# A change to a kernel

A Trainium2 kernel in Tile for eight cores. Each change is traced through the code before it is run; then its result is given, and at the end why.

## The inputs

From the reference program:

~~~python
kernel_name = 'mk_conv_seq_d2_conv_nchw512_ab2378'
~~~

The reference program's inputs, by name, type and shape, before any split over the cores:

~~~text
x: bfloat16 [8, 512, 32, 32]
L0_conv_norm_w: bfloat16 [512]
L0_conv_norm_b: bfloat16 [512]
L0_conv_qkv_w: bfloat16 [1536, 512]
L0_conv_qkv_b: bfloat16 [1536]
L0_conv_proj_w: bfloat16 [512, 512]
L0_conv_proj_b: bfloat16 [512]
L1_conv_gn_w: bfloat16 [512]
L1_conv_gn_b: bfloat16 [512]
L1_conv_proj_w: bfloat16 [1536, 512]
L1_conv_proj_b: bfloat16 [1536]
L1_conv_out_w: bfloat16 [512, 512]
L1_conv_out_b: bfloat16 [512]
~~~

## The kernel

This version passes the check below.

~~~python
import contextlib
from concourse import bass, mybir
from concourse.libnrt import PhysicalAddress, get_dma_mask_from_physical, logical_to_physical_core_id
from concourse.masks import make_identity
BF = mybir.dt.bfloat16
F32 = mybir.dt.float32
ALU = mybir.AluOpType
ACT = mybir.ActivationFunctionType
ET = mybir.EngineType
EPS = 1e-5
SCALE = 0.125
DEN_MIN, DEN_MAX = 1e-20, 1e20
XT = 8
def input_shard_spec():
    return {}
def kernel(tc, ins, outs):
    nc = tc.nc
    PE, DVE, POOL, SCA, SP = nc.tensor, nc.vector, nc.gpsimd, nc.scalar, nc.sync
    x_in = ins["x"].rearrange("b (k p) h w -> p b k (h w)", p=128)
    out_v = outs[0].rearrange("r (k p) h w -> p r k (h w)", p=128)
    with contextlib.ExitStack() as stack:
        const = stack.enter_context(tc.sbuf_pool(name="const", bufs=1))
        wts = stack.enter_context(tc.sbuf_pool(name="wts", bufs=1))
        act = stack.enter_context(tc.sbuf_pool(name="act", bufs=1))
        pp = stack.enter_context(tc.sbuf_pool(name="pp", bufs=8))
        sm = stack.enter_context(tc.sbuf_pool(name="sm", bufs=3))
        psS = stack.enter_context(tc.psum_pool(name="psS", bufs=2))
        psO = stack.enter_context(tc.psum_pool(name="psO", bufs=1))
        psM = stack.enter_context(tc.psum_pool(name="psM", bufs=2))
        manual = stack.enter_context(contextlib.ExitStack())
        manual.enter_context(tc.manual_schedule(engines={ET.PE, ET.Pool}))
        def m_tile():
            return psM.tile([128, 512], F32, name="ps_m", tag="m")
        obank = [psO.tile([128, 256], F32, name=f"obank{i}") for i in range(2)]
        def s_tile():
            return psS.tile([128, 2, 512], F32, name="ps_s", tag="s")
        ident = const.tile([128, 128], BF, name="ident")
        make_identity(nc, ident[:])
        warm = const.tile([128, 1], F32, name="warm")
        DVE.memset(warm[:], 0.0)
        SCA.activation(warm[:], warm[:], ACT.Exp)
        xs = [act.tile([128, 1024], BF, name=f"xs{k}") for k in range(4)]
        for arm in tc.SwitchCoreId([ET.SP], n=512):
            for k in range(4):
                SP.dma_start(out=xs[k][:], in_=x_in[:, arm.logical % 8, k, :])
        WT = {}
        def load_w(L):
            wq = ins["L0_conv_qkv_w"] if L == 0 else ins["L1_conv_proj_w"]
            wp = ins["L0_conv_proj_w"] if L == 0 else ins["L1_conv_out_w"]
            for s in (1, 0, 2):
                t = WT[L, s] = wts.tile([128, 4, 512], BF, name=f"WT{L}_{s}")
                if L == 0:
                    SP.dma_start_transpose(out=t[:], in_=wq[s * 512:(s + 1) * 512])
                else:
                    for h in range(8):
                        SP.dma_start_transpose(out=t[:, :, h * 64:(h + 1) * 64], in_=wq[h * 192 + s * 64:h * 192 + s * 64 + 64])
            t = wts.tile([128, 4, 512], BF, name=f"WT{L}_3")
            SP.dma_start_transpose(out=t[:], in_=wp[:, :])
            WT[L, 3] = t
        def wsl(L, s, k, o, n=1):
            return WT[L, s][:, k, o * 128:(o + n) * 128]
        vec = const.tile([48, 128], BF, name="vec")
        def rows(name):
            return ins[name].rearrange("(t p) -> t p", p=128)
        SCA.dma_start(out=vec[0:4], in_=rows("L0_conv_norm_w"))
        SCA.dma_start(out=vec[4:8], in_=rows("L0_conv_norm_b"))
        SCA.dma_start(out=vec[8:20], in_=rows("L0_conv_qkv_b"))
        SCA.dma_start(out=vec[20:24], in_=rows("L0_conv_proj_b"))
        load_w(0)
        load_w(1)
        POOL.dma_start(out=vec[24:28], in_=rows("L1_conv_gn_w"))
        POOL.dma_start(out=vec[28:32], in_=rows("L1_conv_gn_b"))
        pb = ins["L1_conv_proj_b"].rearrange("(t two s d) -> s t two d", two=2, s=3, d=64)
        for s in range(3):
            POOL.dma_start(out=vec[32 + 4 * s:36 + 4 * s].rearrange("t (two d) -> t two d", two=2), in_=pb[s])
        POOL.dma_start(out=vec[44:48], in_=rows("L1_conv_out_b"))
        def group_matrix(name, val):
            g = const.tile([128, 128], F32, name=name)
            POOL.memset(g[:], val)
            gv = g[:].rearrange("p (g e) -> p g e", e=16)
            POOL.affine_select(out=gv, in_=gv, compare_op=ALU.is_ge, fill=0.0, base=0,
                               pattern=[[-16, 8], [0, 16]], channel_multiplier=1)
            POOL.affine_select(out=gv, in_=gv, compare_op=ALU.is_ge, fill=0.0, base=15,
                               pattern=[[16, 8], [0, 16]], channel_multiplier=-1)
            return g
        G = group_matrix("G", 1.0 / 16.0)
        GS = group_matrix("GS", 1.0 / 16384.0)
        G34 = group_matrix("G34", 0.75 / 16.0)
        ones = const.tile([128, 1], BF, name="ones")
        POOL.memset(ones[:], 1.0)
        mhalf = const.tile([128, 4], F32, name="mhalf")
        POOL.memset(mhalf[:], -0.5)
        wz = const.tile([128, 512], BF, name="wz")
        DVE.memset(wz[:], 0.0)
        def pe_warm(n):
            ps = s_tile()
            for i in range(n):
                PE.matmul(ps[:, i % 2, :], wz[:, 0:128], wz[:], start=True, stop=True)
        vecT = const.tile([128, 48], F32, name="vecT")
        vecB = const.tile([128, 48], BF, name="vecB")
        biasT, biasB, bprime = {}, {}, {}
        for L in range(2):
            biasT[L] = const.tile([128, 12], F32, name=f"biasT{L}")
            biasB[L] = const.tile([128, 4], BF, name=f"biasB{L}")
            bprime[L] = const.tile([128, 4], F32, name=f"bprime{L}")
        def bias_block(L, ss):
            vo = 24 * L
            ps = m_tile()
            for s in ss:
                for o in range(4):
                    for k in range(4):
                        PE.matmul(ps[:, s * 4 + o:s * 4 + o + 1], wsl(L, s, k, o),
                                  vecB[:, vo + 4 + k:vo + 5 + k], start=(k == 0), stop=(k == 3))
            for s in ss:
                sl = slice(s * 4, s * 4 + 4)
                DVE.tensor_tensor(out=biasT[L][:, sl], in0=ps[:, sl], in1=vecT[:, vo + 8 + s * 4:vo + 12 + s * 4], op=ALU.add)
                if s == 2:
                    DVE.tensor_copy(out=biasB[L][:], in_=biasT[L][:, 8:12])
        def bprime_block(L):
            ps = m_tile()
            for o in range(4):
                for k in range(4):
                    PE.matmul(ps[:, o:o + 1], wsl(L, 3, k, o), biasB[L][:, k:k + 1],
                              start=(k == 0), stop=(k == 3))
            DVE.tensor_tensor(out=bprime[L][:], in0=ps[:, 0:4], in1=vecT[:, 24 * L + 20:24 * L + 24], op=ALU.add)
        def gn_scale(L, ps):
            gs = sm.tile([128, 4, 2], F32, name=f"gs{L}", tag="gs", bufs=1)
            DVE.tensor_copy(out=gs[:], in_=ps)
            va = sm.tile([128, 4], F32, name=f"va{L}", tag="va", bufs=1)
            DVE.tensor_tensor(out=va[:], in0=gs[:, :, 0], in1=gs[:, :, 0], op=ALU.mult)
            DVE.scalar_tensor_tensor(out=va[:], in0=gs[:, :, 1], scalar=EPS, in1=va[:], op0=ALU.add, op1=ALU.subtract)
            rs = sm.tile([128, 4], F32, name=f"rs{L}", tag="rs", bufs=1)
            POOL.tensor_tensor(out=rs[:], in0=va[:], in1=mhalf[:], op=ALU.pow)
            a = sm.tile([128, 4], F32, name=f"ga{L}", tag="ga", bufs=1)
            DVE.tensor_tensor(out=a[:], in0=rs[:], in1=vecT[:, 24 * L:24 * L + 4], op=ALU.mult)
            return gs, a
        def gn_apply(L, src, gs, a):
            hs = [act.tile([128, 1024], BF, name=f"h{L}_{k}", tag=f"h{k}") for k in range(4)]
            nb = sm.tile([128, 4], F32, name=f"nb{L}", tag="nb", bufs=1)
            DVE.scalar_tensor_tensor(out=nb[:], in0=gs[:, :, 0], scalar=-1.0, in1=a[:], op0=ALU.mult, op1=ALU.mult)
            for half in range(2):
                sl = slice(half * 512, half * 512 + 512)
                for k in range(4):
                    if half == 0 and k == 2:
                        SCA.activation(hs[k][:, sl], src[k][:, sl], ACT.Identity, bias=nb[:, k:k + 1], scale=a[:, k:k + 1])
                    else:
                        DVE.tensor_scalar(out=hs[k][:, sl], in0=src[k][:, sl], scalar1=gs[:, k, 0:1],
                                          scalar2=a[:, k:k + 1], op0=ALU.subtract, op1=ALU.mult)
            return hs
        den = act.tile([128, 2, 16, 4], F32, name="den")
        y1 = [act.tile([128, 1024], BF, name=f"y1_{k}") for k in range(4)]
        sqj = act.tile([128, 1024], BF, name="sqj")
        mv = sm.tile([128, 4, 2], F32, name="mv", tag="mv", bufs=1)
        m2 = sm.tile([128, 4], F32, name="m2", tag="m2", bufs=1)
        for k in (0, 2, 3):
            st = sm.tile([128, 2, 6], F32, name=f"st{k}", tag=f"st{k}", bufs=1)
            for half in range(2):
                DVE.bn_stats(out=st[:, half, :], in_=xs[k][:, half * 512:(half + 1) * 512])
            DVE.bn_aggr(out=mv[:, k, :], in_=st[:].rearrange("p a b -> p (a b)"))
        SCA.activation(sqj[:], xs[1][:], ACT.Copy, scale=1.0 / 1024.0, accum_out=mv[:, 1, 0:1])
        SCA.activation(sqj[:], xs[1][:], ACT.Square, scale=1.0 / 32.0, accum_out=mv[:, 1, 1:2])
        DVE.tensor_tensor(out=m2[:], in0=mv[:, :, 0], in1=mv[:, :, 0], op=ALU.mult)
        DVE.memset(m2[:, 1:2], 0.0)
        pe_warm(20)
        ps = m_tile()
        pvec = ps[:].bitcast(BF)[:, 0:48]
        PE.transpose(pvec, vec[:], ident[0:48, 0:48])
        DVE.tensor_copy(out=vecT[:], in_=pvec)
        DVE.tensor_copy(out=vecB[:], in_=pvec)
        psg = m_tile()
        psgv = psg[:, 0:8].rearrange("p (k c) -> p k c", c=2)
        PE.matmul(psgv, G[:], mv[:], start=True, stop=False, skip_group_check=True)
        PE.matmul(psgv[:, :, 1], G[:], m2[:], start=False, stop=True, skip_group_check=True)
        gs0, a0 = gn_scale(0, psgv)
        pe_warm(8)
        bias_block(0, (1, 0))
        st1 = [sm.tile([128, 3, 6], F32, name=f"st1_{k}", tag=f"st1_{k}", bufs=1) for k in range(4)]
        lastsum = sm.tile([128, 4, 2], F32, name="lastsum", tag="lastsum", bufs=1)
        ps1 = {}
        def gn1_partial():
            mv1 = sm.tile([128, 4, 2], F32, name="mv1", tag="mv1", bufs=1)
            for k in range(4):
                DVE.bn_aggr(out=mv1[:, k, :], in_=st1[k][:].rearrange("p a b -> p (a b)"))
            m21 = sm.tile([128, 4], F32, name="m21", tag="m21", bufs=1)
            DVE.tensor_tensor(out=m21[:], in0=mv1[:, :, 0], in1=mv1[:, :, 0], op=ALU.mult)
            DVE.tensor_tensor(out=mv1[:, :, 1], in0=m21[:], in1=mv1[:, :, 1], op=ALU.add)
            ps1[0] = m_tile()[:, 0:8].rearrange("p (k c) -> p k c", c=2)
            PE.matmul(ps1[0], G34[:], mv1[:], start=True, stop=False)
        exact = {}
        def layer(L, h, order, plan, emit_out, resid):
            vo = 24 * L
            qT = [act.tile([128, 1024], BF, name=f"qT{L}_{p}", tag=f"qT{p}") for p in range(4)]
            kT = [act.tile([128, 1024], BF, name=f"kT{L}_{p}", tag=f"kT{p}") for p in range(4)]
            V = {}
            for jp in range(4):
                for hh in range(2):
                    V[jp, hh] = act.tile([128, 2, 4, 64], BF, name=f"V{L}_{jp}_{hh}", tag=f"V{jp}_{hh}")
            def qk(s, p, half, eng="dve"):
                ps = m_tile()
                for k in range(4):
                    PE.matmul(ps[:], wsl(L, s, k, p), h[k][:, half * 512:(half + 1) * 512],
                              start=(k == 0), stop=(k == 3))
                dst = (qT if s == 0 else kT)[p][:, half * 512:(half + 1) * 512]
                bias = biasT[L][:, s * 4 + p:s * 4 + p + 1]
                if eng == "act":
                    SCA.activation(dst, ps[:], ACT.Identity, bias=bias)
                else:
                    DVE.tensor_scalar(out=dst, in0=ps[:], scalar1=bias, scalar2=None, op0=ALU.add)
            def vb(jp, hh, eng="dve"):
                ps = m_tile()[:].rearrange("p (j c) -> p j c", j=2)
                for j2 in range(2):
                    jt = jp * 2 + j2
                    for k in range(4):
                        PE.matmul(ps[:, j2, :], h[k][:, jt * 128:(jt + 1) * 128], wsl(L, 2, k, 2 * hh, 2),
                                  start=(k == 0), stop=(k == 3))
                (SCA.copy if eng == "act" else DVE.tensor_copy)(out=V[jp, hh][:], in_=ps.rearrange("p j (h d) -> p j h d", d=64))
            OT = {}
            for iq in range(4):
                OT[iq] = act.tile([128, 4, 256], BF, name=f"OT{L}_{iq}", tag=f"OT{iq}")
            def s_step(p, iq, jp):
                ps = s_tile()
                for j2 in range(2):
                    jt = jp * 2 + j2
                    for c in range(2):
                        for hd in range(2):
                            r = slice(hd * 64, hd * 64 + 64)
                            PE.matmul(ps[c * 64:c * 64 + 64, hd, j2 * 256:(j2 + 1) * 256],
                                      kT[p][r, jt * 128 + c * 64:jt * 128 + c * 64 + 64],
                                      qT[p][r, iq * 256:(iq + 1) * 256], start=True, stop=True)
                P = pp.tile([128, 2, 2, 256], BF, name="P", tag="P")
                SCA.activation(P[:].rearrange("p a b c -> p (a b c)"), ps[:].rearrange("p a b -> p (a b)"),
                               ACT.Exp, scale=SCALE)
                return P
            otiles, asum, tsum, rexp = {}, {}, {}, {}
            def fl(t):
                return t[:].rearrange("p a b c -> p (a b c)")
            def presum(u, jp, P, Pprev):
                if u == 15:
                    return
                if jp == 1:
                    a = sm.tile([128, 2, 2, 256], BF, name="a01", tag="a01", bufs=2)
                    (POOL if L == 0 or u < 9 else DVE).tensor_tensor(out=fl(a), in0=fl(Pprev), in1=fl(P), op=ALU.add)
                    asum[u] = [a]
                elif jp == 3:
                    b = sm.tile([128, 2, 2, 256], BF, name="a23", tag="a23", bufs=2)
                    DVE.tensor_tensor(out=fl(b), in0=fl(Pprev), in1=fl(P), op=ALU.add)
                    if u < 9:
                        a = asum[u][0]
                        DVE.tensor_tensor(out=fl(a), in0=fl(a), in1=fl(b), op=ALU.add)
                    else:
                        asum[u].append(b)
            def av_step(u, p, iq, jp, P):
                if jp == 0:
                    otiles[u] = (obank[0][:], obank[1][:])
                o = otiles[u]
                for j2 in range(2):
                    for half in range(2):
                        for hd in range(2):
                            hg = 2 * p + hd
                            r = slice(half * 64, half * 64 + 64)
                            PE.matmul(o[half][hd * 64:hd * 64 + 64], V[jp, hg // 4][r, j2, hg % 4, :],
                                      P[r, hd, j2, :], start=(jp == 0 and j2 == 0), stop=(jp == 3 and j2 == 1),
                                      skip_group_check=True)
                if jp == 3:
                    t = sm.tile([128, 256], F32, name="t", tag="t")
                    DVE.tensor_copy(out=t[:], in_=o[0])
                    DVE.tensor_tensor(out=t[:], in0=o[1], in1=t[:], op=ALU.add)
                    tsum[u] = t
            def den_finish(u, ps):
                ri = sm.tile([128, 4], F32, name="ri", tag="ri")
                DVE.reciprocal(out=ri[:], in_=ps[:, 0:4])
                rb = sm.tile([128, 2, 2, 64], BF, name="rb", tag="rb")
                (POOL if u < (15 if L == 0 else 9) else DVE).tensor_copy(
                    out=rb[:], in_=ri[:].rearrange("p (h t) -> p t h", h=2).unsqueeze(3).broadcast_to([128, 2, 2, 64]))
                DVE.tensor_copy(out=den[:, L, u, :], in_=ps[:, 0:4])
                rexp[u] = rb
            def den_block(u):
                ps = m_tile()
                parts = [(a, j2) for a in asum.pop(u) for j2 in range(2)]
                for hd in range(2):
                    for it in range(2):
                        for i, (a, j2) in enumerate(parts):
                            PE.matmul(ps[:, hd * 2 + it:hd * 2 + it + 1], a[:, hd, j2, it * 128:(it + 1) * 128], ones[:],
                                      start=(i == 0), stop=(i == len(parts) - 1))
                den_finish(u, ps)
            dlast = []
            def den_direct(jp, P):
                if jp == 0:
                    dlast.append(m_tile())
                ps = dlast[0]
                for j2 in range(2):
                    for hd in range(2):
                        for it in range(2):
                            g = hd * 2 + it
                            PE.matmul(ps[:, g:g + 1], P[:, hd, j2, it * 128:(it + 1) * 128], ones[:],
                                      start=(jp == 0 and j2 == 0 and g == 0), stop=(jp == 3 and j2 == 1 and g == 3),
                                      skip_group_check=True)
                if jp == 3:
                    den_finish(15, ps)
            def norm_block(u, p, iq):
                pv = m_tile()[:].bitcast(BF)[:, 0:256].rearrange("p (t c) -> p t c", t=2)
                rb = rexp.pop(u)
                for it in range(2):
                    PE.transpose(pv[:, it, :], rb[:, it].rearrange("p h d -> p (h d)"), ident[:])
                DVE.tensor_tensor(out=OT[iq][:, p, :], in0=pv.rearrange("p t c -> p (t c)"), in1=tsum.pop(u)[:], op=ALU.mult)
            def proj(iq, o2, ps=None, ks=range(4)):
                if ps is None:
                    ps = m_tile()[:].rearrange("p (o t) -> p o t", o=2)
                res = resid(iq, o2)
                if res is not None and 0 in ks:
                    for oo in range(2):
                        PE.matmul(ps[:, oo, :], ident[:], res[oo], start=(oo == 0), stop=False, skip_group_check=True)
                for k in ks:
                    for oo in range(2):
                        PE.matmul(ps[:, oo, :], wsl(L, 3, k, o2 * 2 + oo), OT[iq][:, k, :],
                                  start=(res is None and k == 0 and oo == 0), stop=(k == 3 and oo == 1), skip_group_check=True)
                if 3 not in ks:
                    return
                for oo in range(2):
                    o = o2 * 2 + oo
                    emit_out(iq, o, ps[:, oo, :], bprime[L][:, o:o + 1])
            if L == 1:
                exact.update(qT=qT, kT=kT, V=V, OT=OT)
            env = dict(qk=qk, vb=vb, proj=proj, bprime=lambda: bprime_block(L), bias=lambda ss: bias_block(L, ss))
            fill = plan(env)
            qk(1, 0, 0, "dve")
            qk(0, 0, 0, "act")
            qk(1, 0, 1, "dve")
            steps = [(u, p, iq, jp) for u, (p, iq) in enumerate(order) for jp in range(4)]
            N = len(steps)
            def add(n, f, *a, front=False):
                fl_ = fill.setdefault(n, [])
                fl_.insert(0 if front else len(fl_), lambda: f(*a))
            for u in range(15):
                add(4 * u + 7, den_block, u, front=True)
                if u < 14:
                    add(4 * u + 9, norm_block, u, *order[u], front=True)
            Ps = {}
            av_at = {}
            for m in range(N):
                av_at.setdefault(m + (4 if m % 4 == 0 else 3), []).append(m)
            for n in range(N + 3):
                if n < N:
                    u, p, iq, jp = steps[n]
                    Ps[n] = s_step(p, iq, jp)
                    if jp == 1:
                        presum(u, jp, Ps[n], Ps[n - 1])
                for f in fill.get(n, []):
                    f()
                for m in av_at.get(n, []):
                    u, p, iq, jp = steps[m]
                    av_step(u, p, iq, jp, Ps[m])
                    if jp == 3:
                        presum(u, jp, Ps[m], Ps[m - 1])
                    if m == 59 and L == 0:
                        proj(2, 0)
                    if u == 15 and jp == 2:
                        for j in range(3):
                            den_direct(j, Ps[60 + j])
                        norm_block(14, *order[14])
            den_direct(3, Ps[63])
            if L == 0:
                proj(2, 1)
            p3 = [s_tile()[:, 0, :].rearrange("p (o t) -> p o t", o=2) for o2 in range(2)]
            proj(3, 0, p3[0], (0, 1, 2))
            if L == 1:
                proj(3, 1, p3[1], (0, 1, 2))
            norm_block(15, *order[15])
            proj(3, 0, p3[0], (3,))
            proj(3, 1, p3[1], (3,) if L == 1 else range(4))
        def mk(env, L):
            fill = {}
            def at(n, f, *a):
                fill.setdefault(n, []).append(lambda: f(*a))
            qk, vb, proj = env["qk"], env["vb"], env["proj"]
            T = [(0, vb, 0, 0), (1, vb, 1, 0), (2, vb, 2, 0), (3, vb, 3, 0), (5, qk, 0, 0, 1, "act"), (7, qk, 1, 1, 0),
                 (9, qk, 0, 1, 0, "act"), (11, env["bias"], (2,)), (11, qk, 1, 1, 1), (13, vb, 0, 1), (15, qk, 0, 1, 1),
                 (17, vb, 1, 1, "act"), (19, qk, 1, 2, 0), (19, env["bprime"]), (21, qk, 0, 2, 0, "act"),
                 (23, qk, 1, 2, 1), (25, vb, 2, 1, "act"), (27, vb, 3, 1), (29, qk, 1, 3, 0, "act"), (31, qk, 0, 3, 0),
                 (33, qk, 1, 3, 1, "act"), (39, qk, 0, 2, 1), (43, qk, 0, 3, 1)]
            if L == 0:
                T += [(47, proj, 0, 0), (49, proj, 0, 1), (55, proj, 1, 0), (57, proj, 1, 1)]
            else:
                T += [(n + o2, proj, iq, o2) for iq, n in ((0, 46), (1, 54), (2, 62)) for o2 in range(2)]
            for n, f, *a in T:
                at(n, f, *a)
            return fill, at
        order = [(0, i) for i in range(4)] + [(1, i) for i in range(4)] + \
                [(2, 0), (3, 0), (2, 1), (3, 1), (2, 2), (3, 2), (2, 3), (3, 3)]
        deferred = []
        def resid_of(src, first):
            return lambda iq, o2: [src[2 + oo][:, iq * 256:(iq + 1) * 256] for oo in range(2)] if iq >= first and o2 else None
        def out0(iq, o, ps, bias):
            sl = slice(iq * 256, (iq + 1) * 256)
            if iq < 3:
                if iq == 2 and o >= 2:
                    SCA.activation(y1[o][:, sl], ps, ACT.Identity, bias=bias)
                else:
                    DVE.scalar_tensor_tensor(out=y1[o][:, sl], in0=ps, scalar=bias, in1=xs[o][:, sl], op0=ALU.add, op1=ALU.add)
                deferred.append(lambda: DVE.bn_stats(out=st1[o][:, iq, :], in_=y1[o][:, sl]))
            elif o >= 2:
                SCA.activation(y1[o][:, sl], ps, ACT.Identity, bias=bias, accum_out=lastsum[:, o, 0:1])
                SCA.activation(sqj[:, 0:256], ps, ACT.Square, bias=bias, accum_out=lastsum[:, o, 1:2])
            else:
                DVE.scalar_tensor_tensor(out=y1[o][:, sl], in0=ps, scalar=bias, in1=xs[o][:, sl], op0=ALU.add, op1=ALU.add,
                                         accum_out=lastsum[:, o, 0:1])
                DVE.scalar_tensor_tensor(out=sqj[:, 256:512], in0=y1[o][:, sl], scalar=0.0, in1=y1[o][:, sl], op0=ALU.add,
                                         op1=ALU.mult, accum_out=lastsum[:, o, 1:2])
        h0 = gn_apply(0, xs, gs0, a0)
        layer(0, h0, order, lambda env: mk(env, 0)[0], out0, resid_of(xs, 2))
        pe_warm(4)
        for f in deferred:
            f()
        gn1_partial()
        bias_block(1, (1, 0))
        PE.matmul(ps1[0], GS[:], lastsum[:], start=False, stop=True)
        gs1, a1 = gn_scale(1, ps1[0])
        pe_warm(9)
        h1 = gn_apply(1, y1, gs1, a1)
        yo_t = [act.tile([128, 1024 + XT * (iq == 3)], BF, name=f"yo{iq}") for iq in range(4)]
        yo = [t[:, 0:1024].rearrange("p (k t) -> p k t", k=4) for t in yo_t]
        every = []
        for c in range(4):
            every.append(act.tile([128, 8, 1024 + XT * (c == 3)], BF, name=f"every{c}"))
        POOL.memset(every[3][:, :, 1024:1024 + XT], 1.0)
        POOL.memset(yo_t[3][:, 1024:1024 + XT], 1.0)
        def out1(iq, o, ps, bias):
            if iq == 3 and o >= 2:
                SCA.activation(yo[iq][:, o, :], ps, ACT.Identity, bias=bias)
            else:
                DVE.scalar_tensor_tensor(out=yo[iq][:, o, :], in0=ps, scalar=bias, in1=y1[o][:, iq * 256:(iq + 1) * 256],
                                         op0=ALU.add, op1=ALU.add)
        layer(1, h1, order, lambda env: mk(env, 1)[0], out1, resid_of(y1, 3))
        dflat = den[:].rearrange("p a b c -> p (a b c)")
        okt = sm.tile([128, 128], BF, name="okt", tag="okt", bufs=1)
        for i, sl in enumerate((slice(0, 124), slice(124, 128))):
            DVE.tensor_scalar(out=okt[:, sl], in0=dflat[:, sl], scalar1=DEN_MAX, scalar2=None, op0=ALU.is_le)
            DVE.scalar_tensor_tensor(out=okt[:, sl], in0=dflat[:, sl], scalar=DEN_MIN, in1=okt[:, sl], op0=ALU.is_ge, op1=ALU.mult)
            DVE.tensor_reduce(out=yo_t[3][:, 1024 + i:1025 + i], in_=okt[:, sl], axis=mybir.AxisListType.X, op=ALU.min)
        groups = [[[1, 4], [5, 2], [6, 3, 7]], [[1, 4], [5, 2], [6, 3, 7]], [[1, 4], [5, 2], [6, 3], [7]], [[1], [4], [5], [2], [6], [3], [7]]]
        sem_of, nsem = {}, 0
        for c in range(4):
            for g in groups[c]:
                for r in g:
                    sem_of[c, r] = nsem
                nsem += 1
        with tc.collective(replica_groups=[list(range(8))], shared_outs=[e[:] for e in every], sems=nsem) as cc:
            for arm in tc.SwitchCoreId([ET.Pool, ET.SP], n=512):
                r = arm.logical % 8
                base = arm.logical - r
                ph = [logical_to_physical_core_id(base + i, arm.node_id_4, trn_type="TRN2") for i in range(8)]
                masks = [get_dma_mask_from_physical(ph[i], ph[0]) for i in range(8)]
                dst = PhysicalAddress.from_phys(ph[0], node_id=arm.node_id_4)
                for c in range(4):
                    sl = slice(c * 256, (c + 1) * 256)
                    if r != 0:
                        cc.remote_dma(every[c][:, r, :], yo_t[c][:], remote_sem=cc.sems[sem_of[c, r]], pid=dst.pnc,
                                      routing_id=dst.rid, dma_engine_mask=masks[r])
                        continue
                    if c == 0:
                        cc.wait_entry_barrier(synchronizes=[e[:] for e in every])
                    SP.dma_start(out=out_v[:, 0, :, sl], in_=yo[c])
                    for g in groups[c]:
                        cc.wait_inc(cc.sems[sem_of[c, g[0]]], sum(bin(masks[i]).count("1") for i in g),
                                    acquire=[every[c][:, i, :] for i in g])
                        for i in g:
                            SP.dma_start(out=out_v[:, i, :, sl], in_=every[c][:, i, 0:1024].rearrange("p (k t) -> p k t", k=4))
        okall = sm.tile([128, 9], F32, name="okall", tag="okall", bufs=1)
        DVE.tensor_tensor(out=okall[:, 0:8], in0=every[3][:, :, 1024], in1=every[3][:, :, 1025], op=ALU.mult)
        DVE.tensor_tensor(out=okall[:, 8:9], in0=yo_t[3][:, 1024:1025], in1=yo_t[3][:, 1025:1026], op=ALU.mult)
        bad = sm.tile([128, 1], BF, name="bad", tag="bad", bufs=1)
        bads = sm.tile([128, 1], F32, name="bads", tag="bads", bufs=1)
        DVE.tensor_reduce(out=bads[:], in_=okall[:], axis=mybir.AxisListType.X, op=ALU.min)
        DVE.tensor_scalar(out=bad[:], in0=bads[:], scalar1=1.0, scalar2=None, op0=ALU.not_equal)
        psb = m_tile()
        PE.matmul(psb[0:1, 0:1], bad[:], ones[:], start=True, stop=True)
        badi = sm.tile([1, 1], mybir.dt.int32, name="badi", tag="badi", bufs=1)
        DVE.tensor_copy(out=badi[:], in_=psb[0:1, 0:1])
        flag = nc.values_load(badi[0:1, 0:1], min_val=0, max_val=128)
        def exact_layer(L, src, emit):
            qT, kT, V, OT = exact["qT"], exact["kT"], exact["V"], exact["OT"]
            mv = sm.tile([128, 4, 2], F32, name="xmv", tag="mv", bufs=1)
            m2 = sm.tile([128, 4], F32, name="xm2", tag="m2", bufs=1)
            for k in range(4):
                st = sm.tile([128, 2, 6], F32, name=f"xst{k}", tag="st0", bufs=1)
                for half in range(2):
                    DVE.bn_stats(out=st[:, half, :], in_=src[k][:, half * 512:(half + 1) * 512])
                DVE.bn_aggr(out=mv[:, k, :], in_=st[:].rearrange("p a b -> p (a b)"))
            DVE.tensor_tensor(out=m2[:], in0=mv[:, :, 0], in1=mv[:, :, 0], op=ALU.mult)
            DVE.tensor_tensor(out=mv[:, :, 1], in0=mv[:, :, 1], in1=m2[:], op=ALU.add)
            psg = m_tile()[:, 0:8].rearrange("p (k c) -> p k c", c=2)
            PE.matmul(psg, G[:], mv[:], start=True, stop=True)
            gs, a = gn_scale(L, psg)
            h = gn_apply(L, src, gs, a)
            for s, dsts in ((0, qT), (1, kT)):
                for p in range(4):
                    for half in range(2):
                        sl = slice(half * 512, half * 512 + 512)
                        ps = m_tile()
                        for k in range(4):
                            PE.matmul(ps[:], wsl(L, s, k, p), h[k][:, sl], start=(k == 0), stop=(k == 3))
                        DVE.tensor_scalar(out=dsts[p][:, sl], in0=ps[:], scalar1=biasT[L][:, s * 4 + p:s * 4 + p + 1],
                                          scalar2=None, op0=ALU.add)
            for jt in range(8):
                ps = m_tile()
                for k in range(4):
                    PE.matmul(ps[:], h[k][:, jt * 128:(jt + 1) * 128], wsl(L, 2, k, 0, 4), start=(k == 0), stop=(k == 3))
                for hh in range(2):
                    DVE.tensor_copy(out=V[jt // 2, hh][:, jt % 2],
                                    in_=ps[:, hh * 256:(hh + 1) * 256].rearrange("p (h d) -> p h d", d=64))
            for hg in range(8):
                p, r = hg // 2, slice(hg % 2 * 64, hg % 2 * 64 + 64)
                for it in range(8):
                    ps = s_tile()
                    for half in range(2):
                        PE.matmul(ps[:, half, :], qT[p][r, it * 128:(it + 1) * 128], kT[p][r, half * 512:(half + 1) * 512],
                                  start=True, stop=True)
                    pf = ps[:].rearrange("p a b -> p (a b)")
                    nm = sm.tile([128, 1], F32, name="nm", tag="nm")
                    rl = sm.tile([128, 1], F32, name="rl", tag="rl")
                    DVE.reduce_max(out=nm[:], in_=pf, axis=mybir.AxisListType.X)
                    DVE.tensor_scalar(out=nm[:], in0=nm[:], scalar1=-SCALE, scalar2=None, op0=ALU.mult)
                    P = pp.tile([128, 2, 2, 256], BF, name="P", tag="P")
                    Pf = P[:].rearrange("p a b c -> p (a b c)")
                    SCA.activation(Pf, pf, ACT.Exp, scale=SCALE, bias=nm[:], accum_out=rl[:])
                    DVE.reciprocal(out=rl[:], in_=rl[:])
                    DVE.tensor_scalar(out=Pf, in0=Pf, scalar1=rl[:], scalar2=None, op0=ALU.mult)
                    pt = m_tile()[:].bitcast(BF)
                    for jt in range(8):
                        PE.transpose(pt[:, jt * 128:(jt + 1) * 128], Pf[:, jt * 128:(jt + 1) * 128], ident[:])
                    PT = pp.tile([128, 2, 2, 256], BF, name="PT", tag="P")
                    PTf = PT[:].rearrange("p a b c -> p (a b c)")
                    DVE.tensor_copy(out=PTf, in_=pt)
                    po = m_tile()[r, 0:128]
                    for jt in range(8):
                        PE.matmul(po, V[jt // 2, hg // 4][:, jt % 2, hg % 4, :], PTf[:, jt * 128:(jt + 1) * 128],
                                  start=(jt == 0), stop=(jt == 7))
                    DVE.tensor_copy(out=OT[it // 2][r, p, it % 2 * 128:it % 2 * 128 + 128], in_=po)
            for iq in range(4):
                for o in range(4):
                    ps = m_tile()[:, 0:256]
                    for k in range(4):
                        PE.matmul(ps, wsl(L, 3, k, o), OT[iq][:, k, :], start=(k == 0), stop=(k == 3))
                    DVE.scalar_tensor_tensor(out=emit(iq, o), in0=ps, scalar=bprime[L][:, o:o + 1],
                                             in1=src[o][:, iq * 256:(iq + 1) * 256], op0=ALU.add, op1=ALU.add)
        with tc.If(flag > 0, preferred_fallthrough_block=False):
            with tc.For_i(0, 8, 1) as b:
                for k in range(4):
                    SP.dma_start(out=xs[k][:], in_=x_in[:, bass.ds(b, 1), k, :].rearrange("p b t -> p (b t)"))
                exact_layer(0, xs, lambda iq, o: y1[o][:, iq * 256:(iq + 1) * 256])
                exact_layer(1, y1, lambda iq, o: yo[iq][:, o, :])
                for c in range(4):
                    SP.dma_start(out=out_v[:, bass.ds(b, 1), :, c * 256:(c + 1) * 256].rearrange("p b k t -> p (b k) t"), in_=yo[c])
~~~

## The check

Each version is built for the chip and then run in the instruction-level simulator with its race detector on. The run must end, and the outputs must be finite and agree with the reference within bounds. A version can fail by a data race, a semaphore race, a deadlock, NaN or inf, wrong values, a read of memory that it has not written, or a refusal by the build. The simulator fills memory that was never written with NaN and refuses most reads of bytes that still belong to an earlier tile. Tile gives a tile its slot at its first write; tiles of one tag take their slots in the order in which the code first writes them, while other ready work may be reordered; a deadlock over slots is found when the kernel is built. The race detector takes semaphore waits and drains, with what follows from them, as order. Queue order serves between TensorE's matmuls and transposes, except in the row-tile case below; on another engine it does not order a compute instruction's write after an earlier compute instruction's read, whatever the distance. It also counts as data races, when nothing orders them, two engines on one PSUM bank and 32-partition quadrant, reads included; two matmuls from different row tiles of one tiling mode into one bank and quadrant; and two Pool instructions in which different Q7 cores both read or both write the same 16 partitions, the cores being counted from each operand's start partition. A wait on an engine's compute instruction covers its earlier compute instructions. Most reads of SBUF or PSUM bytes last written under another tensor's name are refused, padding included.

## Change 1, to the kernel above

~~~diff
--- before.py
+++ after.py
@@ -437,14 +437,8 @@
             DVE.tensor_scalar(out=okt[:, sl], in0=dflat[:, sl], scalar1=DEN_MAX, scalar2=None, op0=ALU.is_le)
             DVE.scalar_tensor_tensor(out=okt[:, sl], in0=dflat[:, sl], scalar=DEN_MIN, in1=okt[:, sl], op0=ALU.is_ge, op1=ALU.mult)
             DVE.tensor_reduce(out=yo_t[3][:, 1024 + i:1025 + i], in_=okt[:, sl], axis=mybir.AxisListType.X, op=ALU.min)
-        groups = [[[1, 4], [5, 2], [6, 3, 7]], [[1, 4], [5, 2], [6, 3, 7]], [[1, 4], [5, 2], [6, 3], [7]], [[1], [4], [5], [2], [6], [3], [7]]]
-        sem_of, nsem = {}, 0
-        for c in range(4):
-            for g in groups[c]:
-                for r in g:
-                    sem_of[c, r] = nsem
-                nsem += 1
-        with tc.collective(replica_groups=[list(range(8))], shared_outs=[e[:] for e in every], sems=nsem) as cc:
+        arrive = [1, 4, 5, 2, 6, 3, 7]
+        with tc.collective(replica_groups=[list(range(8))], shared_outs=[e[:] for e in every], sems=8) as cc:
             for arm in tc.SwitchCoreId([ET.Pool, ET.SP], n=512):
                 r = arm.logical % 8
                 base = arm.logical - r
@@ -454,17 +448,15 @@
                 for c in range(4):
                     sl = slice(c * 256, (c + 1) * 256)
                     if r != 0:
-                        cc.remote_dma(every[c][:, r, :], yo_t[c][:], remote_sem=cc.sems[sem_of[c, r]], pid=dst.pnc,
+                        cc.remote_dma(every[c][:, r, :], yo_t[c][:], remote_sem=cc.sems[r], pid=dst.pnc,
                                       routing_id=dst.rid, dma_engine_mask=masks[r])
                         continue
                     if c == 0:
                         cc.wait_entry_barrier(synchronizes=[e[:] for e in every])
                     SP.dma_start(out=out_v[:, 0, :, sl], in_=yo[c])
-                    for g in groups[c]:
-                        cc.wait_inc(cc.sems[sem_of[c, g[0]]], sum(bin(masks[i]).count("1") for i in g),
-                                    acquire=[every[c][:, i, :] for i in g])
-                        for i in g:
-                            SP.dma_start(out=out_v[:, i, :, sl], in_=every[c][:, i, 0:1024].rearrange("p (k t) -> p k t", k=4))
+                    for i in arrive:
+                        cc.wait_inc(cc.sems[i], bin(masks[i]).count("1"), acquire=[every[c][:, i, :]])
+                        SP.dma_start(out=out_v[:, i, :, sl], in_=every[c][:, i, 0:1024].rearrange("p (k t) -> p k t", k=4))
         okall = sm.tile([128, 9], F32, name="okall", tag="okall", bufs=1)
         DVE.tensor_tensor(out=okall[:, 0:8], in0=every[3][:, :, 1024], in1=every[3][:, :, 1025], op=ALU.mult)
         DVE.tensor_tensor(out=okall[:, 8:9], in0=yo_t[3][:, 1024:1025], in1=yo_t[3][:, 1025:1026], op=ALU.mult)
@@ -476,7 +468,8 @@
         PE.matmul(psb[0:1, 0:1], bad[:], ones[:], start=True, stop=True)
         badi = sm.tile([1, 1], mybir.dt.int32, name="badi", tag="badi", bufs=1)
         DVE.tensor_copy(out=badi[:], in_=psb[0:1, 0:1])
-        flag = nc.values_load(badi[0:1, 0:1], min_val=0, max_val=128)
+        flag = nc.values_load(badi[0:1, 0:1], min_val=0, max_val=128,
+                              skip_runtime_bounds_check_because="a count of 128 partitions that is only compared with 0")
         def exact_layer(L, src, emit):
             qT, kT, V, OT = exact["qT"], exact["kT"], exact["V"], exact["OT"]
             mv = sm.tile([128, 4, 2], F32, name="xmv", tag="mv", bufs=1)
~~~

### Trace

1. The diff, hunk by hunk.
- Hunk 1: `groups`, `sem_of` and `nsem` go. `arrive = [1, 4, 5, 2, 6, 3, 7]` comes in, and `sems=nsem` becomes `sems=8`.
- Hunk 2, sender: `remote_sem=cc.sems[sem_of[c, r]]` becomes `cc.sems[r]`. Destination `every[c][:, r, :]`, source `yo_t[c][:]` and the mask stay.
- Hunk 2, receiver: the wait per group becomes a wait per sender on `cc.sems[i]` for `bin(masks[i]).count("1")`, with `acquire=[every[c][:, i, :]]`, followed by one store.
- Hunk 3: `nc.values_load` gains `skip_runtime_bounds_check_because=...`.

2. Semaphore counts before and after. The old groups held 3, 3, 4 and 7 lists for c = 0 to 3, so `nsem` ended at 17. The new count is 8. Index r runs over 1 to 7 on senders and index i over the same seven on core 0, so `cc.sems[7]` is the highest used and is in range; `cc.sems[0]` is unused. The indices agree between the two sides: the sender with r = 4 raises `cc.sems[4]`, and core 0 waits on `cc.sems[4]` when i = 4.

3. Coverage of the receives. Does every slice still have a wait before its store? For c = 0 the loop waits for i = 1, stores `every[0][:, 1, 0:1024]`, then goes to 4, 5, 2, 6, 3, 7. The same seven come at c = 1, 2 and 3. That makes 28 waits and 28 stores, against 17 waits and 28 stores before. No slice is missed. The removed group waits acquired the same 28 slices in total. The later reads `every[3][:, :, 1024]` and `[..., 1025]` touch columns of chunk 3, whose rows 1 to 7 are acquired at c = 3; row 0 still holds the 1.0 written by `POOL.memset(every[3][:, :, 1024:1024 + XT], 1.0)`.

4. Total increments. Take sender r with a mask of b bits. It runs the c loop four times and raises `cc.sems[r]` by b each time, 4b in all. Core 0 consumes b at each of four waits, also 4b. The totals agree, so a plain shortage that would leave a wait hanging does not arise.

5. Which increments can meet which wait? Before, pair (c, r) had a semaphore used by that chunk alone. Where senders shared one, as in `[6, 3, 7]` at c = 0, the wait asked for `sum(bin(masks[i]).count("1") for i in g)`, the total of everything that would ever be posted to it. Only all of the data could meet that wait. Now four transfers from one sender post to one semaphore, and the first wait asks for a quarter of its eventual total.

6. Are the four transfers of one sender held apart? On a sender the body of the c loop is just:
`cc.remote_dma(every[c][:, r, :], yo_t[c][:], remote_sem=cc.sems[r], ...)`
`continue`
Nothing printed waits for chunk 0 to land before chunk 1 is issued. No acknowledgement runs back from core 0, whose loop only waits and stores. The sources are finished at different times, since `yo_t[0]` is filled by projections placed near step 46 of layer 1 and `yo_t[3]` by the tail. But a source becoming ready does not order the completion of an earlier transfer. Moreover the collective block is written after the whole of `layer(1, ...)`. All four can be in flight together.

7. Trial with numbers. Suppose sender 1 has a mask of two engines, A and B. Transfer c = 0 posts +1 from A and +1 from B, and transfer c = 1 does likewise. Core 0 first waits for 2. Engine A can finish its shares of c = 0 and of c = 1, making the value 2, while B has not yet landed its share of c = 0. The wait passes, and `SP.dma_start(out=out_v[:, 1, :, 0:256], in_=every[0][:, 1, 0:1024]...)` reads partitions that B is still writing. The Trainium skill's page on DMA bandwidth and descriptors describes exactly this: participating engines finish independently, two DMAs in flight sharing one semaphore let a wait pass on the later DMA's early completions, and each in-flight slot needs its own semaphore.

8. Would a single-bit mask close it? With b = 1, every post comes from one engine, and the same page says the increment is a strongly ordered write that lands after that engine's earlier writes. The first increment would then mean that c = 0 had landed. The body of `get_dma_mask_from_physical` is left out, so b is not known from the print. The code counts bits with `bin(masks[i]).count("1")` rather than using 1, which points to masks of several engines. The suspicion therefore stands for any multi-bit mask.

9. Do the later waits repair this? The c = 1 wait on `cc.sems[1]` needs a further 2. With 2 of 8 still possibly from c = 2, the ambiguity repeats. Only the c = 3 wait, at the full 4b, is unambiguous. Thus the `okall` reads of `every[3]` are safe, while the stores of chunks 0 to 2 are not.

10. Entry barrier. `cc.wait_entry_barrier(synchronizes=[e[:] for e in every])` still comes at c = 0, before the first wait, and covers all four tiles. It says nothing about order among arrivals.

11. Hunk 3. `badi` is a [1, 1] int32 written by `DVE.tensor_copy(out=badi[:], in_=psb[0:1, 0:1])`, a count of at most 128. The bounds stay 0 to 128, and the value serves only `flag > 0`. Leaving out a runtime check changes neither the value nor the branch. Whether the keyword is accepted lies in code not printed; the text passed is a reason string of the expected kind.

12. Space and tags. No tile is added or resized, and no PSUM bank is touched.

13. Weighing. The certain structural change is one semaphore per sender shared by four unordered transfers, with waits at partial totals. This should be reported as a wait that different increments can meet. The stale read of `every[0]` follows from the same fault and would be met after the semaphore report. A pass would require single-engine masks, or an order inside `remote_dma` that the printed lines do not show. The forecast is a semaphore race.

Verdict before the run: it fails with a semaphore race (chance of passing: 22 in 100).

### Result

The version failed with a semaphore race.

~~~text
concourse.bass_interp.WorkerRaceCondition: Worker process crashed during simulation: 1 (exit code 1)
Worker 1 raised bass_rust.SemaphoreRace: SP (I-34602) waits for semaphore $102 collective_1_88 >= 16, which can be met by core 1 (I-6613) (incremented it to 16) and also by core 1 (I-6616) (incremented it to 64): on hardware the wait may pass after either.
~~~

## Trying a fix

Steps 5 to 7 found this fault. SP on core 0 waits for 16 on `cc.sems[1]`; core 1's I-6613, raising it to 16, and I-6616, raising it to 64, can each supply that count. Every chunk and sender pair needs its own semaphore.

~~~diff
--- before.py
+++ after.py
@@ -439,5 +439,5 @@
             DVE.tensor_reduce(out=yo_t[3][:, 1024 + i:1025 + i], in_=okt[:, sl], axis=mybir.AxisListType.X, op=ALU.min)
         arrive = [1, 4, 5, 2, 6, 3, 7]
-        with tc.collective(replica_groups=[list(range(8))], shared_outs=[e[:] for e in every], sems=8) as cc:
+        with tc.collective(replica_groups=[list(range(8))], shared_outs=[e[:] for e in every], sems=28) as cc:
             for arm in tc.SwitchCoreId([ET.Pool, ET.SP], n=512):
                 r = arm.logical % 8
@@ -449,5 +449,5 @@
                     sl = slice(c * 256, (c + 1) * 256)
                     if r != 0:
-                        cc.remote_dma(every[c][:, r, :], yo_t[c][:], remote_sem=cc.sems[r], pid=dst.pnc,
+                        cc.remote_dma(every[c][:, r, :], yo_t[c][:], remote_sem=cc.sems[7 * c + r - 1], pid=dst.pnc,
                                       routing_id=dst.rid, dma_engine_mask=masks[r])
                         continue
@@ -456,5 +456,5 @@
                     SP.dma_start(out=out_v[:, 0, :, sl], in_=yo[c])
                     for i in arrive:
-                        cc.wait_inc(cc.sems[i], bin(masks[i]).count("1"), acquire=[every[c][:, i, :]])
+                        cc.wait_inc(cc.sems[7 * c + i - 1], bin(masks[i]).count("1"), acquire=[every[c][:, i, :]])
                         SP.dma_start(out=out_v[:, i, :, sl], in_=every[c][:, i, 0:1024].rearrange("p (k t) -> p k t", k=4))
         okall = sm.tile([128, 9], F32, name="okall", tag="okall", bufs=1)
~~~

Index `7 * c + r - 1` runs from 0 to 27 without repeats, and both sides use it. Each semaphore then receives one transfer's increments and is waited for at their full total, so no later chunk can meet the wait. The waits and stores per sender stay. The risk is the count: 28 semaphores against 17 in the passing kernel, which an allocator limit might refuse. The chip has 256 per core, so a pass is likely. Chance of passing: 84 in 100.

The patched version passed the check.

The run confirms the cure: no race is reported, and the waits per sender stay. It also shows that 28 semaphores are accepted. The patched version was not run on a chip. What it gives up is one semaphore per sender. "Every chunk and sender pair needs its own semaphore" is too strong: the kernel before the change passes with `[6, 3, 7]` sharing one, because its wait asks for the full total.

## Why change 1 failed

The rule that decides the case is the detector's: a remote increment that could help to meet a wait which does not count it must be ordered after that wait, or after the increments that the wait counts. Here nothing gives either order. The message names two increments that can each meet the wait, and the Trainium skill's DMA page describes the same hazard for DMAs in flight on one semaphore. Before the change, `sem_of[c, r]` kept the chunks apart, and each wait asked for its group's full sum.

On a chip the printed arithmetic permits harm, likely though not run: 15 engines of chunk 0 and one of chunk 1 also make 16, so the store may read stale bytes, as the DMA page reports from trn2. The reported pair alone, 16 or 64, would not show it.

The trace in hindsight. The forecast was right. Steps 5 and 6 decided it: one semaphore per sender, partial totals, and four sends that nothing holds apart. Step 13 is false where it takes single-engine masks as a way to pass: the detector reports a remote increment that could help to meet a wait which does not count it, when nothing orders it after that wait or after the increments that the wait counts, and here it sets whole transfers against each other, so the number of engines in the mask does not decide the report. Step 8's argument concerns only the landing of data on a chip.

Step 8 left the mask's bit count open because the body of `get_dma_mask_from_physical` is not printed. The message settles it for sender 1: 16, where step 7 used two engines as an example. Step 11 left open whether the new keyword of `nc.values_load` is accepted. The failing version was built and reached the simulator with that call, so the build takes it. The stale read named in steps 7 and 13 is not shown by the run, which stopped at the semaphore report. In the patched version it is closed by waits for the full total of each semaphore.

To carry over. When a change merges the semaphores of several remote transfers, check whether any wait asks for less than all that can be posted to its semaphore, and whether anything makes the sender hold the next transfer until that wait has passed or the increments that it counts have arrived.
